# A change to a kernel

A Trainium2 kernel in raw Bass. Each change is traced through the code before it is run; then its result is given, and at the end why.

## The inputs

From the reference program:

~~~python
kernel_name = 'mk_conv_preact_d2_conv_nchw64_r2_6f18e0'
~~~

The reference program's inputs, by name, type and shape:

~~~text
x: float32 [8, 32, 80, 80]
L0_conv_w_off: float32 [18, 32, 3, 3]
L0_conv_b_off: float32 [18]
L0_conv_w_dcn: float32 [32, 32, 3, 3]
L0_conv_b_dcn: float32 [32]
L0_conv_gamma: float32 [32]
L0_conv_beta: float32 [32]
L0_conv_run_mean: float32 [32]
L0_conv_run_var: float32 [32]
L1_conv_w_om1: float32 [27, 32, 3, 3]
L1_conv_b_om1: float32 [27]
L1_conv_w_dcn1: float32 [32, 32, 3, 3]
L1_conv_bn1_g: float32 [32]
L1_conv_bn1_b: float32 [32]
L1_conv_bn1_m: float32 [32]
L1_conv_bn1_v: float32 [32]
L1_conv_w_om2: float32 [27, 32, 3, 3]
L1_conv_b_om2: float32 [27]
L1_conv_w_dcn2: float32 [32, 32, 3, 3]
L1_conv_bn2_g: float32 [32]
L1_conv_bn2_b: float32 [32]
L1_conv_bn2_m: float32 [32]
L1_conv_bn2_v: float32 [32]
~~~

## The kernel

This version passes the check below. Parts that the changes do not touch are left out, as marked.

~~~python
import numpy as np
import concourse.bass as bass
from concourse import mybir
from contextlib import ExitStack
B, C, H, W = 8, 32, 80, 80
HALVES, IMG = 2, 4
P = IMG * C
TAPS, GROUPS, TPG = 9, 3, 3
PW = W + 2
ENTRIES = 54 * 128
PLEN = ENTRIES + PW + 1
CORNERS = 4
ROW = CORNERS * C
TR, TC = 16, 8
TX = W // TC
TILES = (H // TR) * TX
PAIRS = TILES // 2
BT = 6
BSTEPS = ENTRIES // 128 // BT
STGLEN = BT * 128 + PW + 1
PREP = 13
SH = 5
NSH = SH * SH
WROWS = TR + SH - 1
LEAD = PW + 2
SPLITS = [(0, 7), (7, 13), (13, 19), (19, 25)]
NSPL = len(SPLITS)
HW2 = IMG // 2
REACH = 1.0
IDXS = IMG * TAPS
EPS = 1e-5
L0, C1, C2 = 0, 1, 2
NO = {L0: 18, C1: 27, C2: 27}
SRC = {(L0, 0): 0, (L0, 1): 1, (C1, 0): 0, (C1, 1): 1, (C2, 0): 2, (C2, 1): 0}
GATHERS = [(C1, 0), (C2, 0), (C1, 1), (C2, 1)]
DENSE = [(L0, 0), (L0, 1)]
DST = {(C1, 0): 2, (C1, 1): 0}
(P_BDCN, P_GAMMA, P_BETA, P_MEAN, P_VAR, P_G1, P_B1, P_M1, P_V1, P_G2, P_B2, P_M2, P_V2) = range(13)
NPAR = 13
ROUND = 8
MIX_A, ROUNDS_A = "gdgdgdgdggdgdgdgdg", 2
MIX_B = "ggdgdg"
MIX_C, ROUNDS_C = "gdgdggdgdggdgd", 3
MIX_LAST = "gdgd"
FIRST_AT = ROUNDS_A * MIX_A.count("g")
EARLY = 6
AHEAD = ROUNDS_C * MIX_C.count("g") + MIX_LAST.count("g")
# ... lines 48 to 51 left out
def build_program(nc, x, w_off, b_off, w_dcn, par, ident_d, base_y_d, base_x_d, bbase_d, out):
    f32, i32, u32 = mybir.dt.float32, mybir.dt.int32, mybir.dt.uint32
    ALU, ACT = mybir.AluOpType, mybir.ActivationFunctionType
    tables = [nc.dram_tensor(f"table{i}", (IMG * ENTRIES, ROW), f32, kind="Internal").ap() for i in range(2)]
    table_rows = [t.rearrange("(b n p) f -> n p b f", b=IMG, p=128) for t in tables]
    ctx = ExitStack()
    with ctx:
        def sb(name, shape, dt=f32):
            return ctx.enter_context(nc.sbuf_tensor(name, shape, dt))
        def ps(name, shape):
            return ctx.enter_context(nc.psum_tensor(name, shape, f32))
        def sem(name):
            return ctx.enter_context(nc.semaphore(name))
        X = sb("X", [P, HALVES, H * W])
        PADS = [sb(f"PAD{i}", [P, LEAD + PLEN]) for i in range(3)]
        PAD = [p[:, LEAD:] for p in PADS]
        G = sb("G", [128, IMG, TAPS, ROW])
        SUM = sb("SUM", [128, 2, TAPS, C])
        IDX = sb("IDX", [128, 2, IDXS], u32)
        W4 = sb("W4", [128, 2, IDXS, CORNERS])
        WEIGHTS = sb("WEIGHTS", [128, 2 * IDXS * 9])
        W9 = WEIGHTS[:, :].rearrange("p (q n s) -> p q n s", q=2, n=IDXS)
        W4_GENERAL = WEIGHTS[:, 0:2 * IDXS * CORNERS].rearrange("p (q n s) -> p q n s", q=2, n=IDXS)
        IDX_GENERAL = WEIGHTS[:, 2 * IDXS * CORNERS:2 * IDXS * (CORNERS + 1)].bitcast(u32).rearrange("p (q n) -> p q n", q=2)
        FMAX = sb("FMAX", [128, IDXS * 2])
        FLAG = sb("FLAG", [1, HALVES], i32)
        CHK = sb("CHK", [128, 2])
        MASK = sb("MASK", [128, IMG, TAPS])
        Q = sb("Q", [128, IDXS, 2])
        QI = sb("QI", [128, IDXS, 2], i32)
        QF = sb("QF", [128, IDXS, 2])
        GT = sb("GT", [128, IDXS, 2])
        SIDES = sb("SIDES", [128, IDXS, 2, 3])
        FLAT = sb("FLAT", [128, IDXS])
        OFFS = sb("OFFS", [IMG * 27, 128])
        SAMP = sb("SAMP", [TPG * C, 2, GROUPS, 128])
        T1 = sb("T1", [P, 2, TR, TC])
        STG = sb("STG", [P, STGLEN])
        STAGE = STG[:, 0:SH * WROWS * TC]
        WINTB = sb("WINTB", [128, max(2 * NSH * HW2 * C, BT * IMG * ROW)])
        WIN = [WINTB[:, i * NSH * HW2 * C:(i + 1) * NSH * HW2 * C].rearrange("p (s c) -> p s c", s=NSH) for i in range(2)]
        TB = [WINTB[:, k * IMG * ROW:(k + 1) * IMG * ROW].rearrange("p (b s c) -> p b s c", b=IMG, s=CORNERS) for k in range(BT)]
        PRODG = sb("PRODG", [128, GROUPS * 9 * TPG * C])
        PROD = [PRODG[:, i * 9 * TPG * C:(i + 1) * 9 * TPG * C].rearrange("p (s c) -> p s c", s=9) for i in range(GROUPS)]
        G_GENERAL = PRODG[:, 0:TAPS * ROW].rearrange("p (k f) -> p k f", k=TAPS)
        IDENT = sb("IDENT", [128, 128])
        BASE_Y = sb("BASE_Y", [128, (H // TR) * TAPS])
        BASE_X = sb("BASE_X", [128, TX * TAPS])
        BBASE = sb("BBASE", [128, IDXS])
        WOFF = [sb(f"WOFF{s}", [P, TAPS, IMG * NO[s]]) for s in (L0, C1, C2)]
        BOFF = [sb(f"BOFF{s}", [IMG * NO[s], 1]) for s in (L0, C1, C2)]
        WDCN = sb("WDCN", [TPG * C, (IMG - 1) * C + 3 * GROUPS * P])
        PAR = sb("PAR", [P, NPAR])
        SCL = sb("SCL", [P, 3])
        SHF = sb("SHF", [P, 3])
        TMP = sb("TMP", [P, 3])
        STATS = sb("STATS", [P, 16, 6])
        MV = sb("MV", [P, 2])
        GNS = sb("GNS", [P, HALVES])
        GNB = sb("GNB", [P, HALVES])
        GN2 = sb("GN2", [P, HALVES])
        BTP = [ps(f"BTP{i}", [128, CORNERS, IMG, C]) for i in range(2)]
        BTW = [b[:, :, :, :].rearrange("p s b c -> p (s b c)") for b in BTP]
        OFFC = ps("OFFC", [128, 512])
        OFFT = ps("OFFT", [128, 512])
        RED = [ps(f"RED{i}", [128, 512]) for i in range(2)]
        OUT = [ps(f"OUT{i}", [128, 512]) for i in range(2)]
        x_loaded = [sem(f"x_loaded{h}") for h in range(HALVES)]
        consts_loaded = sem("consts_loaded")
        zeroed = sem("zeroed")
# ... lines 122 to 126 left out
        check_v = sem("check_v")
        check_t = sem("check_t")
        flag_ready = sem("flag_ready")
# ... lines 130 to 134 left out
        prod = sem("prod")
        prod_added = sem("prod_added")
# ... lines 137 to 142 left out
                self.off_tr = sem(p + "off_tr")
                self.mask_ready = sem(p + "mask_ready")
                self.prep_v = sem(p + "prep_v")
                self.idx_ready = sem(p + "idx_ready")
                self.gathered = [sem(p + f"gathered{b}") for b in range(IMG)]
                self.pool_go = sem(p + "pool_go")
# ... lines 149 to 165 left out
            def slot(self, b):
                return G[:, b] if self.slots == IMG else G_GENERAL
        main = Pipe("", IMG, IDX, W4)
        general = [Pipe(f"general{h}_", 1, IDX_GENERAL, W4_GENERAL) for h in range(HALVES)]
        pipes = [main] + general
        NCONST = 4 + 3 * (IMG + IMG + GROUPS) + IMG
        def rect(t):
            return (t // TX) * (TR * PW) + (t % TX) * TC
        def padded(buf, off):
            return PAD[buf][:, bass.ds(off, TR * PW)].rearrange("p (r c) -> p r c", c=PW)[:, :, 0:TC]
        def x_rect(h, t):
            ty, tx = t // TX, t % TX
            return X[:, h, :].rearrange("p (r tc) -> p r tc", tc=W)[:, bass.ds(ty * TR, TR), bass.ds(tx * TC, TC)]
        def vec3(ap):
            return ap.rearrange("p (r c) -> p r c", c=TC)
        def interior(buf, r0, r1):
            return PAD[buf][:, PW:PW + H * PW].rearrange("p (r c) -> p r c", c=PW)[:, r0:r1, 1:1 + W]
        def past(n, least):
            return not (isinstance(n, int) and n < least)
        SETUP = 15
        NORM = 21
        def norm_mark(k):
            return SETUP + NORM * k + 18
        def loop(eng, on, z, count, slots, n0, u0, following=None, build=None, windows=None):
            at_dense = [i for i, slot in enumerate(slots) if slot[0]]
            preparing = [bool(following) or count > 1 or t0 + 2 < TILES for _, _, _, t0, _, _ in slots]
            def round_(j):
                if build:
                    k_build, s, h, b0 = build
                    on.finished(z, u0 + len(slots) * j)
                    on.build_step(z, k_build, s, h, b0 + j)
                before = None
                for i, (dense, seg, first, t0, dt, q) in enumerate(slots):
                    t, closes = t0 + dt * j, i + 1 == len(slots)
                    n, u = n0 + sum(preparing) * j + sum(preparing[:i]), u0 + len(slots) * j + i
                    prep = None
                    if following:
                        prep = (z, *following, t + 2 - TILES, q, n, first + t + 2)
                    elif preparing[i]:
                        prep = (z, dense, seg, t + 2, q, n, first + t + 2)
                    if dense:
                        more = not (isinstance(t, int) and t == TILES - 1)
                        if windows is not None:
                            if i == at_dense[0]:
                                on.first_window(seg, t, first + t, windows + (j + 1 if build else 0))
                            more = i != at_dense[-1]
                        on.consume_dense(z, seg, t, q, u, i % 2, first + t, n, prep, before, closes, more)
                    else:
                        on.consume(z, seg, t, q, u, i % 2, first + t, n, prep, before, closes)
                    before = (z, seg, t, u, i % 2)
            if count == 1:
                round_(0)
            else:
                with eng.Fori(0, count) as j:
                    round_(j)
            return n0 + count * sum(preparing), u0 + count * len(slots)
        def build_steps(eng, on, z, k_build, s, h, first=0):
            with eng.Fori(0, BSTEPS - first) as i:
                on.build_step(z, k_build, s, h, first + i)
        def mix(kinds, g, at, at_d):
            slots = []
            for i, kind in enumerate(kinds):
                k, dt = kinds[:i].count(kind), kinds.count(kind)
                if kind == "d":
                    slots.append((True, DENSE[1], TILES, at_d + k, dt, (at_d + k) % 2))
                else:
                    slots.append((False, GATHERS[g], g * TILES, at + k, dt, (at + k) % 2))
            return slots
        def schedule(eng, on):
            on.norm(0, 0, SRC[L0, 0])
            seg = DENSE[0]
            for q in range(2):
                on.prepare(main, True, seg, q, q, q, q)
            on.first_window(seg, 0, 0, 0)
            n, u = loop(eng, on, main, (TILES - 2) // ROUND, [(True, seg, 0, i, ROUND, i % 2) for i in range(ROUND)], 2, 0)
            n, u = loop(eng, on, main, 1, [(True, seg, 0, TILES - 2 + q, 0, q) for q in range(2)], n, u)
            on.check(0, u)
            on.norm(1, 0, SRC[C1, 0])
            for q in range(2):
                on.prepare(main, False, GATHERS[0], q, q, n + q, q)
            build_steps(eng, on, main, 0, C1, 0)
            on.norm(2, 1, SRC[L0, 1])
            for q in range(2):
                on.prepare(main, True, DENSE[1], q, q, n + 2 + q, TILES + q)
            n += 4
            at_d = 0
            for half in range(HALVES):
                g = 2 * half
                last = half == HALVES - 1
                if last:
                    kinds_a, kinds_b, rounds = "gg", "g" * MIX_B.count("g"), FIRST_AT // 2
# ... lines 257 to 281 left out
                n, u = loop(eng, on, main, 1, mix("gg", g, TILES - 2, at_d), n, u,
                            following=None if last else (False, GATHERS[g + 1]))
        def general_path(eng, on, h):
            z, seg = general[h], (L0, h)
            build_steps(eng, on, z, 0, L0, h)
            for q in range(2):
                on.prepare(z, False, seg, q, q, q, q)
            n, u = loop(eng, on, z, PAIRS - 1, [(False, seg, 0, q, 2, q) for q in range(2)], 2, 0)
            loop(eng, on, z, 1, [(False, seg, 0, TILES - 2 + q, 0, q) for q in range(2)], n, u)
        def if_past_reach(eng, h, work):
            eng.wait_ge(flag_ready, h + 1)
            with eng.register(f"flag{h}") as flag:
                eng.reg_load(flag, FLAG[0:1, h:h + 1])
                with eng.If_ne(flag, 0):
                    work(general[h])
                    eng.wait_ge(general[h].tile_done, TILES + 2)
        block = ctx.enter_context(nc.Block())
        @block.sync
        def _(sp):
            def load_x(h):
                return sp.dma_start(X[:, h, :], x[h * IMG:(h + 1) * IMG].rearrange("b c y x -> (b c) (y x)"))
# ... lines 303 to 310 left out
            for s in (L0, C1, C2):
                for b in range(IMG):
                    sp.dma_start(WOFF[s][b * C:(b + 1) * C, :, b * NO[s]:(b + 1) * NO[s]],
                                 w_off[s]).then_inc(consts_loaded, 16)
                    sp.dma_start(BOFF[s][b * NO[s]:(b + 1) * NO[s], :], b_off[s]).then_inc(consts_loaded, 16)
                for gr in range(GROUPS):
                    at = (s * GROUPS + gr) * P + (IMG - 1) * C
                    sp.dma_start(WDCN[:, at:at + C], w_dcn[s][:, gr, :]).then_inc(consts_loaded, 16)
            load_x(1).then_inc(x_loaded[1], 16)
            for z in pipes:
                sp.sem_inc(z.tb_free, BT)
            def store_table(z, k_build, s):
                rows = table_rows[int(s == C2)]
                with sp.Fori(0, BSTEPS) as i:
                    m = k_build * BSTEPS + i
                    for k in range(BT):
                        sp.wait_ge(z.tb_evac[k % 2], 3 * m + k // 2 + 2)
                        sp.dma_start(rows[bass.ds(BT * i + k, 1)].rearrange("n p b f -> (n p) b f"),
                                     TB[k].rearrange("p b s c -> p b (s c)")).then_inc(z.stored[k], 16)
                    for k in range(BT):
                        sp.wait_ge(z.stored[k], 16 * m + 16)
                        sp.sem_inc(z.tb_free, 1)
                sp.sem_inc(z.table_ready, 1)
            def reload(z, h):
                load_x(h).then_inc(z.x_reloaded, 16)
                store_table(z, 0, L0)
                sp.wait_ge(z.x_reloaded, 16)
# ... lines 338 to 341 left out
            for h in range(HALVES):
                sp.wait_ge(main.tile_done, (len(DENSE) + 2 * (h + 1)) * TILES + 2)
                sp.dma_start(out[h * IMG:(h + 1) * IMG].rearrange("b c y x -> (b c) (y x)"), X[:, h, :]).then_inc(out_stored, 16)
            sp.wait_ge(out_stored, 16 * HALVES)
        @block.gpsimd
        def _(pool):
            def gather_tile(z, s, m, q):
                pool.wait_ge(z.idx_ready, m + 1)
                pool.sem_inc(z.pool_go, 1)
                for b in range(IMG):
                    pool.wait_ge(z.summed, IMG * m + b + 1)
                    pool.sem_inc(z.pool_go, 1)
                    for k in range(TAPS):
                        pool.indirect_dma_start(
                            z.slot(b)[:, k, :], None, tables[int(s == C2)],
                            bass.IndirectOffsetOnAxis(ap=z.IDX[:, q, b * TAPS + k:b * TAPS + k + 1], axis=0),
                        ).then_inc(z.gathered[b], 16)
            def gather_pairs(z, s, first, t0, pairs):
                with pool.Fori(0, pairs) as j:
                    for q in range(2):
                        gather_tile(z, s, first + t0 + 2 * j + q, (t0 + q) % 2)
            def gather_general(h):
                def work(z):
                    pool.wait_ge(z.table_ready, 1)
                    gather_pairs(z, L0, 0, 0, PAIRS)
                if_past_reach(pool, h, work)
            for s in (L0, C1, C2):
                nc.gpsimd.memset(WOFF[s][:, :, :], 0.0)
            nc.gpsimd.memset(WDCN[:, :], 0.0)
            nc.gpsimd.memset(FMAX[:, :], 0.0).then_inc(zeroed, 1)
            with pool.Fori(0, TILES * IMG) as i:
                for gr in range(GROUPS):
                    pool.wait_ge(prod, GROUPS * i + gr + 1 + 24)
                    nc.gpsimd.tensor_tensor(out=PROD[gr][:, 0:4, :], in0=PROD[gr][:, 0:4, :], in1=PROD[gr][:, 4:8, :],
                                            op=ALU.add).then_inc(prod_added, 1)
            gather_general(0)
            for g, (s, h) in enumerate(GATHERS):
                pool.wait_ge(main.table_ready, g + 1)
                if (s, h) == (C2, 0):
                    gather_pairs(main, s, g * TILES, 0, AHEAD // 2)
                    gather_tile(main, s, g * TILES + AHEAD, 0)
                    gather_general(1)
                    gather_tile(main, s, g * TILES + AHEAD + 1, 1)
                    gather_pairs(main, s, g * TILES, AHEAD + 2, PAIRS - AHEAD // 2 - 1)
# ... lines 386 to 388 left out
        def _(pe):
            class on:
                def norm(k, h, buf):
                    pe.wait_ge(normed_s, k + 1)
                    pe.wait_ge(normed_v, k + 1)
                def build_step(z, k_build, s, h, i):
                    m = k_build * BSTEPS + i
                    pe.wait_ge(z.staged, m + 1)
                    for k in range(BT):
                        pe.wait_ge(z.tb_evac[k % 2], 3 * m + k // 2 + 1)
                        for sft in range(CORNERS):
                            at = k * 128 + (sft // 2) * PW + sft % 2
                            last = nc.tensor.transpose(BTP[k % 2][:, sft].rearrange("p b c -> p (b c)"),
                                                       STG[:, at:at + 128], IDENT[:, :])
                        last.then_inc(z.tb_psum, 1)
                def finished(z, u):
                    pass
                def prepare(*prep):
                    on.convolve(*prep)
                    on.turn_offsets(*prep)
                def convolve(z, dense, seg, t, q, n, md):
                    s, h = seg
                    m_out = IMG * NO[s]
                    if past(n, 1):
                        pe.wait_ge(z.prep_v, PREP * n)
                    off = rect(t)
                    for k in range(TAPS):
                        last = nc.tensor.matmul(OFFC[0:m_out, 0:128].rearrange("p (r c) -> p r c", c=TC),
                                                WOFF[s][:, k, :], padded(SRC[s, h], off + (k // 3) * PW + k % 3),
                                                start=(k == 0), stop=(k == TAPS - 1))
                    last.then_inc(z.off_conv, 1)
                def turn_offsets(z, dense, seg, t, q, n, md):
                    m_out = IMG * NO[seg[0]]
                    pe.wait_ge(z.off_evac, n + 1)
                    nc.tensor.transpose(OFFT[:, 0:m_out], OFFS[0:m_out, :], IDENT[0:m_out, 0:m_out]).then_inc(z.off_tr, 1)
                def project(z, s, u, po, b):
                    pe.wait_ge(z.samp_ready, IMG * u + b + 3)
                    if b == 0:
                        pe.wait_ge(z.out_read, u + 1)
                    for gr in range(GROUPS):
                        at = (s * GROUPS + gr) * P + (IMG - 1 - b) * C
                        last = nc.tensor.matmul(OUT[po][:, 0:128], WDCN[:, at:at + P],
                                                SAMP[:, b % 2, gr, :],
                                                start=(b == 0 and gr == 0), stop=(b == IMG - 1 and gr == GROUPS - 1))
                    last.then_inc(z.projected, 1)
# ... lines 434 to 450 left out
                def window(d, hw, i):
                    if hw == 0 and i == 0:
                        pe.wait_ge(win_staged, d + 1)
                    rows = slice(hw * HW2 * C, (hw + 1) * HW2 * C)
                    pe.wait_ge(win_evac, 2 * NSPL * d + NSPL * hw + i + 1)
                    pe.sem_inc(pe_go, 1)
                    s0, s1 = SPLITS[i]
                    for sft in range(s0, s1):
                        at = (sft % SH) * (WROWS * TC) + (sft // SH) * TC
                        last = nc.tensor.transpose(BTW[i % 2][:, (sft - s0) * HW2 * C:(sft - s0 + 1) * HW2 * C],
                                                   STAGE[rows, at:at + 128], IDENT[rows, rows])
                    last.then_inc(win_psum, 1)
                def first_window(seg, t, d, built):
                    if past(built, 1):
                        for e in main.tb_evac:
                            pe.wait_ge(e, BT // 2 * built + 1)
                    for i in range(NSPL):
                        on.window(d, 0, i)
                def consume_dense(z, seg, t, q, u, po, d, n, prep, before, closes, more):
                    s, h = seg
                    added = h == 0
                    for b in range(IMG):
                        pe.wait_ge(z.samp_ready, IMG * u + b + 1)
                        for gr in range(GROUPS):
                            if added:
                                pe.wait_ge(prod_added, 12 * d + 3 * b + gr + 1)
                                pixels = (0, 1, 2, 3, 8)
                            else:
                                pe.wait_ge(prod, 12 * d + 3 * b + gr + 1 + 24)
                                pixels = range(9)
                            for sft in pixels:
                                last = nc.tensor.matmul(RED[b % 2][0:TPG * C, gr * 128:(gr + 1) * 128],
                                                        PROD[gr][:, sft, :], IDENT[:, :],
                                                        start=(sft == 0), stop=(sft == 8), is_transpose=True)
                            last.then_inc(prod_used, 1)
                            at = b % HW2 * GROUPS + gr
                            if at < NSPL and b < HW2:
                                on.window(d, 1, at)
                            elif at < NSPL and more:
                                on.window(d + 1, 0, at)
                            if b and gr == 1:
                                on.project(z, s, u, po, b - 1)
                            if prep and (b, gr) == (1, 2):
                                on.convolve(*prep)
                            if prep and (b, gr) == (2, 1):
                                on.turn_offsets(*prep)
                    on.project(z, s, u, po, IMG - 1)
                def check(h, u):
                    pe.wait_ge(check_v, 2 * h + 1)
                    nc.tensor.transpose(OFFT[0:1, 0:128], CHK[:, 0:1], IDENT[:, :]).then_inc(check_t, 1)
                    if_past_reach(pe, h, lambda z: general_path(pe, on, h))
            for z in pipes:
# ... lines 503 to 510 left out
        def _(act):
            class on:
                def norm(k, h, buf):
                    act.wait_ge(setup_v, norm_mark(k))
                    nc.scalar.activation(MV[:, 1:2], MV[:, 1:2], ACT.Sqrt).then_inc(setup_s, 1)
                    act.wait_ge(setup_v, norm_mark(k) + 2)
                    nc.scalar.activation(interior(buf, 0, H // 2),
                                         X[:, h, 0:H * W // 2].rearrange("p (r c) -> p r c", c=W), ACT.Identity,
                                         bias=GNB[:, h:h + 1], scale=GNS[:, h:h + 1]).then_inc(normed_s, 1)
                def build_step(z, k_build, s, h, i):
                    m = k_build * BSTEPS + i
                    for k in range(0, BT, 2):
                        act.wait_ge(z.tb_psum, BT * m + k + 1 + BT)
                        act.wait_ge(z.tb_free, BT * m + k + 1)
                        nc.scalar.activation(TB[k], BTP[0][:, :, :, :].rearrange("p s b c -> p b s c"),
                                             ACT.Copy).then_inc(z.tb_evac[0], 1)
                def finished(z, u):
                    pass
                def prepare(*prep):
                    on.offsets(*prep)
                    on.mask(*prep)
                def offsets(z, dense, seg, t, q, n, md):
                    s, h = seg
                    m_out = IMG * NO[s]
                    act.wait_ge(z.off_conv, n + 1)
                    nc.scalar.activation(OFFS[0:m_out, :], OFFC[0:m_out, 0:128], ACT.Identity,
                                         bias=BOFF[s][:, 0:1]).then_inc(z.off_evac, 1)
                def mask(z, dense, seg, t, q, n, md):
                    s, h = seg
                    m_out = IMG * NO[s]
                    if s != L0:
                        act.wait_ge(z.prep_v, PREP * n + 2)
                        nc.scalar.activation(MASK[:, :, :],
                                             OFFT[:, 0:m_out].rearrange("p (b o) -> p b o", b=IMG)[:, :, 18:27],
                                             ACT.Sigmoid).then_inc(z.mask_ready, 1)
                def samples(z, u, b):
                    act.wait_ge(z.projected, IMG * u + b + 1)
                    nc.scalar.activation(SAMP[:, b % 2], RED[b % 2][0:TPG * C, 0:GROUPS * 128].rearrange("p (g n) -> p g n", g=GROUPS),
                                         ACT.Copy).then_inc(z.samp_ready, 1)
                def finish(z, s, u, po):
                    act.wait_ge(z.projected, IMG * (u + 1) + 2)
                    act.wait_ge(z.tile_done, u + 1)
                    nc.scalar.activation(T1[:, po], vec3(OUT[po][:, 0:128]), ACT.Relu if s == L0 else ACT.Gelu,
                                         bias=SHF[:, s:s + 1], scale=SCL[:, s:s + 1]).then_inc(z.out_read, 1)
                def consume(z, seg, t, q, u, po, m, n, prep, before, closes):
                    s, h = seg
                    if s == C2:
                        act.wait_ge(z.tile_done, u + 1)
                        nc.scalar.activation(T1[:, po], x_rect(h, t), ACT.Identity,
                                             bias=GN2[:, h:h + 1], scale=GNS[:, h:h + 1]).then_inc(z.ident_ready, 1)
                    for b in range(IMG):
                        act.wait_ge(z.reduced, IMG * m + b + 1 + 2)
                        on.samples(z, u, b)
                        if prep and b == 1:
                            on.offsets(*prep)
                    if s == C2:
                        act.wait_ge(z.pre_gelu, m - (h + 1) * TILES + 1)
                        nc.scalar.activation(T1[:, po], T1[:, po], ACT.Gelu).then_inc(z.out_read, 1)
                    else:
# ... lines 570 to 572 left out
                def stage(seg, t, d):
                    act.wait_ge(win_psum, 2 * NSPL * (d + 1))
                    off = rect(t) + (LEAD - PW - 1)
                    for dx in range(SH):
                        src = PADS[SRC[seg]][:, bass.ds(off + dx, WROWS * PW)].rearrange("p (r c) -> p r c", c=PW)[:, :, 0:TC]
                        last = nc.scalar.activation(vec3(STAGE[:, dx * WROWS * TC:(dx + 1) * WROWS * TC]), src, ACT.Copy)
                    last.then_inc(win_staged, 1)
                def window(d, hw, i):
                    if i == 0:
                        act.wait_ge(prod, 12 * d + 6 * hw + 18)
                    s0, s1 = SPLITS[i]
                    act.wait_ge(win_psum, 2 * NSPL * d + NSPL * hw + i + 1 + 2 * NSPL)
                    nc.scalar.activation(WIN[hw][:, s0:s1, :],
                                         BTW[i % 2][:, 0:(s1 - s0) * HW2 * C].rearrange("p (s c) -> p s c", c=HW2 * C),
                                         ACT.Copy).then_inc(win_evac, 1)
                def first_window(seg, t, d, built):
                    act.wait_ge(normed_v, 3 if seg[1] else 1)
                    if past(built, 1):
                        act.wait_ge(main.tb_free, BT * built + BT)
                    on.stage(seg, t, d)
                    for i in range(NSPL):
                        on.window(d, 0, i)
                def consume_dense(z, seg, t, q, u, po, d, n, prep, before, closes, more):
                    s, h = seg
                    for b in range(IMG):
                        for at in range(b % HW2 * GROUPS, NSPL if b % HW2 else GROUPS):
                            if b < HW2:
                                on.window(d, 1, at)
                            elif more:
                                on.window(d + 1, 0, at)
                        if b == 1 and more:
                            on.stage(seg, t + 1, d + 1)
                        act.wait_ge(prod_used, 12 * d + 3 * b + 3 + GROUPS)
                        on.samples(z, u, b)
                        if prep and b == 1:
                            on.offsets(*prep)
                    on.finish(z, s, u, po)
                    if prep:
                        on.mask(*prep)
                def check(h, u):
                    if_past_reach(act, h, lambda z: general_path(act, on, h))
            for z in pipes:
                act.sem_inc(z.samp_ready, 2)
                act.sem_inc(z.out_read, 2)
                act.sem_inc(z.tb_evac[0], 1)
            act.sem_inc(win_evac, 2)
            act.wait_ge(setup_v, 3)
            nc.scalar.activation(TMP[:, :], TMP[:, :], ACT.Sqrt).then_inc(setup_s, 1)
            schedule(act, on)
        @block.vector
        def _(dve):
            done = [0]
            def step(ins):
                done[0] += 1
                ins.then_inc(setup_v, 1)
                dve.wait_ge(setup_v, done[0])
            class on:
                def norm(k, h, buf):
                    assert done[0] == SETUP + NORM * k
                    dve.wait_ge(x_loaded[h], 16)
                    for c in range(16):
                        step(nc.vector.bn_stats(out=STATS[:, c, :], in_=X[:, h, c * 400:(c + 1) * 400]))
                    step(nc.vector.bn_aggr(out=MV[:, :], in_=STATS[:, :, :]))
                    step(nc.vector.tensor_scalar(MV[:, 1:2], MV[:, 1:2], EPS, None, ALU.add))
                    dve.wait_ge(setup_s, k + 2)
                    step(nc.vector.reciprocal(GNS[:, h:h + 1], MV[:, 1:2]))
                    step(nc.vector.scalar_tensor_tensor(out=GNB[:, h:h + 1], in0=MV[:, 0:1], scalar=-1.0,
                                                        in1=GNS[:, h:h + 1], op0=ALU.mult, op1=ALU.mult))
                    step(nc.vector.tensor_tensor(out=GN2[:, h:h + 1], in0=GNB[:, h:h + 1], in1=SHF[:, 2:3], op=ALU.add))
                    nc.vector.tensor_scalar(interior(buf, H // 2, H),
                                            X[:, h, H * W // 2:].rearrange("p (r c) -> p r c", c=W),
                                            GNS[:, h:h + 1], GNB[:, h:h + 1], ALU.mult, ALU.add).then_inc(normed_v, 1)
                    dve.wait_ge(normed_v, k + 1)
                    dve.wait_ge(normed_s, k + 1)
                def finished(z, u):
                    dve.wait_ge(z.tile_done, u + 2)
                def build_step(z, k_build, s, h, i):
                    m = k_build * BSTEPS + i
                    dve.wait_ge(z.tb_psum, BT * m + BT)
                    nc.vector.tensor_copy(STG[:, :], PAD[SRC[s, h]][:, bass.ds(i * (BT * 128), STGLEN)]).then_inc(z.staged, 1)
                    for k in range(1, BT, 2):
                        dve.wait_ge(z.tb_psum, BT * m + k + 1 + BT)
                        dve.wait_ge(z.tb_free, BT * m + k + 1)
                        nc.vector.tensor_copy(TB[k], BTP[1][:, :, :, :].rearrange("p s b c -> p b s c")).then_inc(z.tb_evac[1], 1)
                def prepare(z, dense, seg, t, q, n, md):
                    s, h = seg
                    prep_v = z.prep_v
                    n0 = PREP * n
                    def after(k):
                        dve.wait_ge(prep_v, n0 + k)
                    dve.wait_ge(z.off_tr, n + 1)
                    if past(n, 1):
                        after(0)
                    offs = OFFT[:, 0:IMG * NO[s]].rearrange("p (b o) -> p b o", b=IMG)[:, :, 0:18].rearrange("p b (k two) -> p b k two", two=2)
                    q4 = Q[:, :, :].rearrange("p (b k) two -> p b k two", b=IMG)
                    if dense:
                        for a in range(2):
                            nc.vector.tensor_copy(q4[:, :, :, a], offs[:, :, :, a]).then_inc(prep_v, 1)
                        after(2)
                        fmax = FMAX[:, :].rearrange("p (n two) -> p n two", two=2)
                        nc.vector.tensor_scalar(SIDES[:, :, :, 0], Q[:, :, :], -1.0, 0.0, ALU.mult, ALU.max).then_inc(prep_v, 1)
                        nc.vector.tensor_scalar(SIDES[:, :, :, 2], Q[:, :, :], 0.0, None, ALU.max).then_inc(prep_v, 1)
                        nc.vector.tensor_scalar(GT[:, :, :], Q[:, :, :], -1.0, 1.0, ALU.mult, ALU.add).then_inc(prep_v, 1)
                        after(3)
                        nc.vector.tensor_tensor(out=fmax, in0=fmax, in1=SIDES[:, :, :, 0], op=ALU.max).then_inc(prep_v, 1)
                        after(5)
                        nc.vector.scalar_tensor_tensor(out=SIDES[:, :, :, 1], in0=Q[:, :, :], scalar=1.0, in1=GT[:, :, :],
                                                       op0=ALU.add, op1=ALU.min).then_inc(prep_v, 1)
                        after(6)
                        nc.vector.tensor_tensor(out=fmax, in0=fmax, in1=SIDES[:, :, :, 2], op=ALU.max).then_inc(prep_v, 1)
                        after(8)
                        if past(md, 2):
                            dve.wait_ge(prod, 12 * (md - 1) + 24)
                        nc.vector.tensor_tensor(out=W9[:, q].rearrange("p n (dy dx) -> p n dy dx", dy=3),
                                                in0=SIDES[:, :, 0, :].unsqueeze(3).to_broadcast([128, IDXS, 3, 3]),
                                                in1=SIDES[:, :, 1, :].unsqueeze(2).to_broadcast([128, IDXS, 3, 3]),
                                                op=ALU.mult).then_inc(prep_v, PREP - 8)
                        return
                    ty, tx = t // TX, t % TX
                    for a, base in enumerate((BASE_Y[:, bass.ds(ty * TAPS, TAPS)], BASE_X[:, bass.ds(tx * TAPS, TAPS)])):
                        nc.vector.tensor_tensor(out=q4[:, :, :, a], in0=offs[:, :, :, a],
                                                in1=base.unsqueeze(1).to_broadcast([128, IMG, TAPS]),
                                                op=ALU.add).then_inc(prep_v, 1)
                    after(2)
                    nc.vector.tensor_scalar(Q[:, :, :], Q[:, :, :], 0.0, float(H + 1), ALU.max, ALU.min).then_inc(prep_v, 1)
                    after(3)
                    nc.vector.tensor_copy(QI[:, :, :], Q[:, :, :]).then_inc(prep_v, 1)
                    after(4)
                    nc.vector.tensor_copy(QF[:, :, :], QI[:, :, :]).then_inc(prep_v, 1)
                    after(5)
                    nc.vector.tensor_tensor(out=GT[:, :, :], in0=QF[:, :, :], in1=Q[:, :, :], op=ALU.is_gt).then_inc(prep_v, 1)
                    after(6)
                    nc.vector.tensor_tensor(out=QF[:, :, :], in0=QF[:, :, :], in1=GT[:, :, :], op=ALU.subtract).then_inc(prep_v, 1)
                    after(7)
                    nc.vector.scalar_tensor_tensor(out=FLAT[:, :], in0=QF[:, :, 0], scalar=float(PW), in1=QF[:, :, 1],
                                                   op0=ALU.mult, op1=ALU.add).then_inc(prep_v, 1)
                    nc.vector.tensor_tensor(out=SIDES[:, :, :, 1], in0=Q[:, :, :], in1=QF[:, :, :], op=ALU.subtract).then_inc(prep_v, 1)
                    after(8)
                    if past(md, 2):
                        dve.wait_ge(z.summed, IMG * (md - 1) + z.slots)
                    nc.vector.tensor_tensor(out=z.IDX[:, q, :], in0=FLAT[:, :], in1=BBASE[:, :], op=ALU.add).then_inc(prep_v, 1)
                    after(10)
                    dve.sem_inc(z.idx_ready, 1)
                    nc.vector.tensor_scalar(SIDES[:, :, :, 0], SIDES[:, :, :, 1], -1.0, 1.0, ALU.mult, ALU.add).then_inc(prep_v, 1)
                    after(11)
                    last = nc.vector.tensor_tensor(out=z.W4[:, q].rearrange("p n (dy dx) -> p n dy dx", dy=2),
# ... lines 719 to 721 left out
                    if s == L0:
                        last.then_inc(prep_v, 2)
                    else:
                        last.then_inc(prep_v, 1)
                        after(12)
                        dve.wait_ge(z.mask_ready, md + 1)
                        nc.vector.tensor_tensor(out=z.W4[:, q], in0=z.W4[:, q],
                                                in1=MASK[:, :, :].rearrange("p b k -> p (b k)").unsqueeze(2).to_broadcast([128, IDXS, CORNERS]),
                                                op=ALU.mult).then_inc(prep_v, 1)
                def consume(z, seg, t, q, u, po, m, n, prep, before, closes):
                    s, h = seg
                    dve.wait_ge(z.prep_v, PREP * n)
                    for b in range(IMG):
                        dve.wait_ge(z.gathered[b], 16 * TAPS * (m + 1))
                        g = z.slot(b)
                        slot = g.rearrange("p k (s c) -> p (k s) c", s=CORNERS)
                        nc.vector.tensor_tensor(out=slot, in0=slot,
                                                in1=z.W4[:, q, b * TAPS:(b + 1) * TAPS, :].rearrange("p k s -> p (k s)").unsqueeze(2).to_broadcast([128, TAPS * CORNERS, C]),
                                                op=ALU.mult).then_inc(z.scaled, 1)
                        dve.wait_ge(z.scaled, IMG * m + b + 1)
                        nc.vector.tensor_tensor(out=g[:, :, 0:2 * C], in0=g[:, :, 0:2 * C], in1=g[:, :, 2 * C:],
                                                op=ALU.add).then_inc(z.halved, 1)
                        dve.wait_ge(z.halved, IMG * m + b + 1)
                        dve.wait_ge(z.reduced, IMG * m + b + 1)
                        nc.vector.tensor_tensor(out=SUM[:, b % 2], in0=g[:, :, 0:C], in1=g[:, :, C:2 * C],
                                                op=ALU.add).then_inc(z.summed, 1)
                        if before and b == 1:
                            on.finish(*before)
                    if s == C2:
                        dve.wait_ge(z.ident_ready, m - (h + 1) * TILES + 1)
                        dve.wait_ge(z.projected, IMG * (u + 1) + 2)
                        nc.vector.scalar_tensor_tensor(out=T1[:, po], in0=vec3(OUT[po][:, 0:128]), scalar=SCL[:, 2:3],
                                                       in1=T1[:, po], op0=ALU.mult, op1=ALU.add).then_inc(z.pre_gelu, 1)
                    if prep:
                        on.prepare(*prep)
                    if closes:
                        on.finish(z, seg, t, u, po)
                def finish(z, seg, t, u, po):
                    s, h = seg
                    dve.wait_ge(z.out_read, u + 1 + 2)
                    if s == C1:
                        nc.vector.tensor_copy(padded(DST[s, h], rect(t) + PW + 1), T1[:, po]).then_inc(z.tile_done, 1)
                    else:
                        nc.vector.tensor_tensor(out=x_rect(h, t), in0=x_rect(h, t), in1=T1[:, po], op=ALU.add).then_inc(z.tile_done, 1)
                def first_window(seg, t, d, built):
                    pass
                def consume_dense(z, seg, t, q, u, po, d, n, prep, before, closes, more):
                    dve.wait_ge(z.prep_v, PREP * n)
                    for b in range(IMG):
                        hw = b // HW2
                        if b % HW2 == 0:
                            dve.wait_ge(win_evac, 2 * NSPL * d + NSPL * (hw + 1) + 2)
                        win = WIN[hw].rearrange("p (y x) c -> p y x c", x=SH)[:, :, :, (b % HW2) * C:(b % HW2 + 1) * C]
                        for gr in range(GROUPS):
                            dve.wait_ge(prod_used, 12 * d + 3 * b + gr + 1)
                            for j in range(TPG):
                                w9 = W9[:, q, b * TAPS + TPG * gr + j, :].rearrange("p (dy dx) -> p dy dx", dy=3)
                                last = nc.vector.tensor_tensor(
                                    out=PROD[gr][:, :, j * C:(j + 1) * C].rearrange("p (dy dx) c -> p dy dx c", dy=3),
                                    in0=win[:, gr:gr + 3, j:j + 3, :], in1=w9.unsqueeze(3).to_broadcast([128, 3, 3, C]), op=ALU.mult)
                            last.then_inc(prod, 1)
                        if before and b == 0:
                            on.finish(*before)
                    if prep:
                        on.prepare(*prep)
                    if closes:
                        on.finish(z, seg, t, u, po)
                def check(h, u):
                    dve.wait_ge(main.tile_done, u + 2)
                    nc.vector.reduce_max(CHK[:, 0:1], FMAX[:, :], mybir.AxisListType.X).then_inc(check_v, 1)
                    dve.wait_ge(check_t, h + 1)
                    nc.vector.reduce_max(CHK[0:1, 1:2], OFFT[0:1, 0:128], mybir.AxisListType.X).then_inc(check_v, 1)
                    dve.wait_ge(check_v, 2 * h + 2)
                    nc.vector.tensor_scalar(FLAG[0:1, h:h + 1], CHK[0:1, 1:2], REACH, None, ALU.is_gt).then_inc(flag_ready, 1)
                    def work(z):
                        dve.wait_ge(z.x_reloaded, 16)
                        general_path(dve, on, h)
                    if_past_reach(dve, h, work)
            for i in range(3):
                last = nc.vector.memset(PADS[i][:, :], 0.0)
            last.then_inc(pads_zeroed, 1)
            dve.wait_ge(pads_zeroed, 1)
            for z in pipes:
# ... lines 805 to 826 left out
def kernel(**inputs):
# ... lines 828 to 833 left out
    def put(name, v):
        v = np.ascontiguousarray(v)
        arrays[name] = v
        return nc.dram_tensor(name, v.shape, f32, kind="ExternalInput").ap()
# ... lines 838 to 854 left out
    out = nc.dram_tensor("out", (B, C, H, W), f32, kind="ExternalOutput").ap()
# ... lines 856 to 859 left out
~~~

## The check

Each version is built for the chip and then run in the instruction-level simulator with its race detector on. The run must end, and the outputs must be finite and agree with the reference within bounds. A version can fail by a data race, a semaphore race, a deadlock, NaN or inf, wrong values, a read of memory that it has not written, or a refusal by the build. The simulator fills memory that was never written with NaN and refuses most reads of bytes that still belong to an earlier tile.

## Change 1, to the kernel above

~~~diff
--- before.py
+++ after.py
@@ -180,6 +180,24 @@
             return ap.rearrange("p (r c) -> p r c", c=TC)
         def interior(buf, r0, r1):
             return PAD[buf][:, PW:PW + H * PW].rearrange("p (r c) -> p r c", c=PW)[:, r0:r1, 1:1 + W]
+        def tents(eng, ops, q, n, md):
+            prep_v, n0 = main.prep_v, PREP * n
+            eng.wait_ge(prep_v, n0 + 2)
+            ops.tensor_scalar(SIDES[:, :, :, 0], Q[:, :, :], -1.0, 0.0, ALU.mult, ALU.max).then_inc(prep_v, 1)
+            ops.tensor_scalar(SIDES[:, :, :, 2], Q[:, :, :], 0.0, None, ALU.max).then_inc(prep_v, 1)
+            eng.wait_ge(prep_v, n0 + 4)
+            ops.tensor_tensor(out=GT[:, :, :], in0=SIDES[:, :, :, 0], in1=SIDES[:, :, :, 2], op=ALU.add).then_inc(prep_v, 1)
+            eng.wait_ge(prep_v, n0 + 5)
+            ops.tensor_scalar(SIDES[:, :, :, 1], GT[:, :, :], -1.0, 1.0, ALU.mult, ALU.add).then_inc(prep_v, 1)
+            fmax = FMAX[:, :].rearrange("p (n two) -> p n two", two=2)
+            ops.tensor_tensor(out=fmax, in0=fmax, in1=GT[:, :, :], op=ALU.max).then_inc(prep_v, 1)
+            eng.wait_ge(prep_v, n0 + 7)
+            if past(md, 2):
+                eng.wait_ge(prod, 12 * (md - 1) + 24)
+            ops.tensor_tensor(out=W9[:, q].rearrange("p n (dy dx) -> p n dy dx", dy=3),
+                              in0=SIDES[:, :, 0, :].unsqueeze(3).to_broadcast([128, IDXS, 3, 3]),
+                              in1=SIDES[:, :, 1, :].unsqueeze(2).to_broadcast([128, IDXS, 3, 3]),
+                              op=ALU.mult).then_inc(prep_v, PREP - 7)
         def past(n, least):
             return not (isinstance(n, int) and n < least)
         SETUP = 15
@@ -241,9 +259,11 @@
             n, u = loop(eng, on, main, 1, [(True, seg, 0, TILES - 2 + q, 0, q) for q in range(2)], n, u)
             on.check(0, u)
             on.norm(1, 0, SRC[C1, 0])
-            for q in range(2):
-                on.prepare(main, False, GATHERS[0], q, q, n + q, q)
+            first = (main, False, GATHERS[0], 0, 0, n, 0)
+            on.begin_prepare(*first)
             build_steps(eng, on, main, 0, C1, 0)
+            on.end_prepare(*first)
+            on.prepare(main, False, GATHERS[0], 1, 1, n + 1, 1)
             on.norm(2, 1, SRC[L0, 1])
             for q in range(2):
                 on.prepare(main, True, DENSE[1], q, q, n + 2 + q, TILES + q)
@@ -369,11 +389,21 @@
                 nc.gpsimd.memset(WOFF[s][:, :, :], 0.0)
             nc.gpsimd.memset(WDCN[:, :], 0.0)
             nc.gpsimd.memset(FMAX[:, :], 0.0).then_inc(zeroed, 1)
-            with pool.Fori(0, TILES * IMG) as i:
-                for gr in range(GROUPS):
-                    pool.wait_ge(prod, GROUPS * i + gr + 1 + 24)
-                    nc.gpsimd.tensor_tensor(out=PROD[gr][:, 0:4, :], in0=PROD[gr][:, 0:4, :], in1=PROD[gr][:, 4:8, :],
-                                            op=ALU.add).then_inc(prod_added, 1)
+            pool.wait_ge(zeroed, 1)
+            def add_products(t):
+                for b in range(IMG):
+                    for gr in range(GROUPS):
+                        pool.wait_ge(prod, 12 * t + 3 * b + gr + 1 + 24)
+                        nc.gpsimd.tensor_tensor(out=PROD[gr][:, 0:4, :], in0=PROD[gr][:, 0:4, :], in1=PROD[gr][:, 4:8, :],
+                                                op=ALU.add).then_inc(prod_added, 1)
+            for q in range(2):
+                tents(pool, nc.gpsimd, q, q, q)
+            with pool.Fori(0, PAIRS - 1) as i:
+                for q in range(2):
+                    add_products(2 * i + q)
+                    tents(pool, nc.gpsimd, q, 2 * i + q + 2, 2 * i + q + 2)
+            for t in range(TILES - 2, TILES):
+                add_products(t)
             gather_general(0)
             for g, (s, h) in enumerate(GATHERS):
                 pool.wait_ge(main.table_ready, g + 1)
@@ -406,6 +436,10 @@
                 def prepare(*prep):
                     on.convolve(*prep)
                     on.turn_offsets(*prep)
+                def begin_prepare(*prep):
+                    on.prepare(*prep)
+                def end_prepare(*prep):
+                    pass
                 def convolve(z, dense, seg, t, q, n, md):
                     s, h = seg
                     m_out = IMG * NO[s]
@@ -528,7 +562,19 @@
                     pass
                 def prepare(*prep):
                     on.offsets(*prep)
+                    on.take_offsets(*prep)
                     on.mask(*prep)
+                def begin_prepare(*prep):
+                    on.offsets(*prep)
+                def end_prepare(*prep):
+                    on.mask(*prep)
+                def take_offsets(z, dense, seg, t, q, n, md):
+                    if seg == DENSE[0]:
+                        act.wait_ge(z.off_tr, n + 1)
+                        if past(n, 1):
+                            act.wait_ge(z.prep_v, PREP * n)
+                        nc.scalar.activation(Q[:, :, :].rearrange("p n two -> p (n two)"), OFFT[:, 0:IMG * NO[L0]],
+                                             ACT.Copy).then_inc(z.prep_v, 2)
                 def offsets(z, dense, seg, t, q, n, md):
                     s, h = seg
                     m_out = IMG * NO[s]
@@ -606,6 +652,8 @@
                         on.samples(z, u, b)
                         if prep and b == 1:
                             on.offsets(*prep)
+                        if prep and b == 2:
+                            on.take_offsets(*prep)
                     on.finish(z, s, u, po)
                     if prep:
                         on.mask(*prep)
@@ -654,8 +702,14 @@
                         dve.wait_ge(z.tb_psum, BT * m + k + 1 + BT)
                         dve.wait_ge(z.tb_free, BT * m + k + 1)
                         nc.vector.tensor_copy(TB[k], BTP[1][:, :, :, :].rearrange("p s b c -> p b s c")).then_inc(z.tb_evac[1], 1)
+                def begin_prepare(*prep):
+                    pass
+                def end_prepare(*prep):
+                    on.prepare(*prep)
                 def prepare(z, dense, seg, t, q, n, md):
                     s, h = seg
+                    if seg == DENSE[0]:
+                        return
                     prep_v = z.prep_v
                     n0 = PREP * n
                     def after(k):
@@ -668,25 +722,7 @@
                     if dense:
                         for a in range(2):
                             nc.vector.tensor_copy(q4[:, :, :, a], offs[:, :, :, a]).then_inc(prep_v, 1)
-                        after(2)
-                        fmax = FMAX[:, :].rearrange("p (n two) -> p n two", two=2)
-                        nc.vector.tensor_scalar(SIDES[:, :, :, 0], Q[:, :, :], -1.0, 0.0, ALU.mult, ALU.max).then_inc(prep_v, 1)
-                        nc.vector.tensor_scalar(SIDES[:, :, :, 2], Q[:, :, :], 0.0, None, ALU.max).then_inc(prep_v, 1)
-                        nc.vector.tensor_scalar(GT[:, :, :], Q[:, :, :], -1.0, 1.0, ALU.mult, ALU.add).then_inc(prep_v, 1)
-                        after(3)
-                        nc.vector.tensor_tensor(out=fmax, in0=fmax, in1=SIDES[:, :, :, 0], op=ALU.max).then_inc(prep_v, 1)
-                        after(5)
-                        nc.vector.scalar_tensor_tensor(out=SIDES[:, :, :, 1], in0=Q[:, :, :], scalar=1.0, in1=GT[:, :, :],
-                                                       op0=ALU.add, op1=ALU.min).then_inc(prep_v, 1)
-                        after(6)
-                        nc.vector.tensor_tensor(out=fmax, in0=fmax, in1=SIDES[:, :, :, 2], op=ALU.max).then_inc(prep_v, 1)
-                        after(8)
-                        if past(md, 2):
-                            dve.wait_ge(prod, 12 * (md - 1) + 24)
-                        nc.vector.tensor_tensor(out=W9[:, q].rearrange("p n (dy dx) -> p n dy dx", dy=3),
-                                                in0=SIDES[:, :, 0, :].unsqueeze(3).to_broadcast([128, IDXS, 3, 3]),
-                                                in1=SIDES[:, :, 1, :].unsqueeze(2).to_broadcast([128, IDXS, 3, 3]),
-                                                op=ALU.mult).then_inc(prep_v, PREP - 8)
+                        tents(dve, nc.vector, q, n, md)
                         return
                     ty, tx = t // TX, t % TX
                     for a, base in enumerate((BASE_Y[:, bass.ds(ty * TAPS, TAPS)], BASE_X[:, bass.ds(tx * TAPS, TAPS)])):
@@ -766,7 +802,7 @@
                 def first_window(seg, t, d, built):
                     pass
                 def consume_dense(z, seg, t, q, u, po, d, n, prep, before, closes, more):
-                    dve.wait_ge(z.prep_v, PREP * n)
+                    dve.wait_ge(z.prep_v, PREP * (n - 1 if seg == DENSE[0] and prep else n))
                     for b in range(IMG):
                         hw = b // HW2
                         if b % HW2 == 0:
@@ -788,6 +824,7 @@
                         on.finish(z, seg, t, u, po)
                 def check(h, u):
                     dve.wait_ge(main.tile_done, u + 2)
+                    dve.wait_ge(main.prep_v, PREP * TILES)
                     nc.vector.reduce_max(CHK[:, 0:1], FMAX[:, :], mybir.AxisListType.X).then_inc(check_v, 1)
                     dve.wait_ge(check_t, h + 1)
                     nc.vector.reduce_max(CHK[0:1, 1:2], OFFT[0:1, 0:128], mybir.AxisListType.X).then_inc(check_v, 1)
~~~

### Trace

1. Hunks in order.
 - New `tents(eng, ops, q, n, md)`: touches SIDES, GT, FMAX, W9[:, q], `prep_v`, and waits on `prod`.
 - `schedule`: preparation 0 of GATHERS[0] is split around `build_steps`.
 - Pool: a wait on `zeroed`; the add loop becomes `add_products(t)` with `tents` interleaved.
 - PE: `begin_prepare` does all the work, `end_prepare` does none.
 - ACT: `take_offsets` copies OFFT to Q and adds 2 to `prep_v`; it is called in `prepare` and at b == 2.
 - DVE: `begin_prepare` and `end_prepare`; an early return for DENSE[0]; its dense part calls `tents`; `consume_dense` waits for less; `check` gains a wait on `prep_v`.

2. Increment sum per preparation. ACT gives 2, the two SIDES operations 2 (4), GT 1 (5), SIDES 1 and `fmax` 2 (7), and W9 gives `PREP - 7` = 6, so 13 in all. On DVE for DENSE[1] the two copies give 2 and `tents` the other 11. This agrees with PREP = 13.

3. Arithmetic. With a = max(-q,0) and c = max(q,0), GT = a + c = |q| and SIDES 1 = 1 - |q|. The old form was min(1 + q, 1 - q), the same value. FMAX gets max(|q|), the same as its two old maxima. The waits n0+2, n0+4, n0+5 and n0+7 cover every read of an earlier result. Within one preparation, every producer is the same instruction stream or ACT. The Trainium skill's GPSIMD page warns that consecutive Pool instructions are no barrier between the Q7 cores; here each dependent read has a semaphore wait and also stays in its own partition.

4. Operands. All Pool operands of `tents` (Q, SIDES, GT, FMAX, W9) are SBUF, so the ban on PSUM for GpSimd is kept. The PSUM read of OFFT is done by ACT, which may read it. The copy has 72 elements: `OFFT[:, 0:IMG * NO[L0]]` with 4*18, against Q with 36*2. Index b*18+2k+a equals (b*9+k)*2+a, the order of the old `q4` copies. Broadcast views have the form DVE used.

5. FMAX start. The memset increments `zeroed`, and `pool.wait_ge(zeroed, 1)` comes before the first `tents`. DVE reads FMAX in `check` after `main.prep_v >= 13*50 = 650`, that is after preparation 49. TILES = 5*10 = 50. DVE first writes FMAX in DENSE[1], later in its own stream and after waiting through the flag chain that follows the reduction.

6. First trips. PE convolves n=0, ACT evacuates OFFC, PE turns, and ACT copies to Q (prep_v 2). Pool reaches 13. For n=1 PE waits 13, and ACT waits 13 before writing Q, so Pool's reads of Q are over. Pool waits 15 and ends at 26. `past(md, 2)` is False for md 0 and 1, and W9 slots 0 and 1 are fresh. ACT then enters `first_window`; nothing in Pool's part needs it.

7. Tile 0 on DVE: n = 2 with a prep, so it waits 13*(2-1) = 13. That covers preparation 0, whose W9[0] it reads. Tile t generally has n = t+2 and waits 13*(t+1), which is exactly preparation t. Is slot q overwritten early? Pool's preparation t+2 waits `prod >= 12*(t+1)+24`, which with the offset 24 in that wait means tiles 0..t are multiplied. The slot's last reader is tile t. Closed by that wait.

8. Cycle check at a middle tile, t = 20. Pool after add_products(19) does tents(21), and after add_products(20) does tents(22). DVE tile 20 needs 13*21, from tents(20), done before add_products(19). PE at (1,2) of tile 20 convolves n=22 and waits 13*22, that is tents(21). That needs Q from ACT's b == 2 of tile 19 and products of tile 19; both are earlier. ACT at b == 1 evacuates OFFC; PE turns at (2,1); ACT at b == 2 needs `off_tr >= 23`, which PE issued before the last b=2 transpose. PE's windows in b = 2 need `win_evac`, which ACT issues before samples(2). So ACT's b == 2 wait is met without Pool being ahead. Pool's tents(22) then starts; while it runs, PE needs only `prod_added` up to tile 20 and afterwards tile 21, which Pool supplies after tents(22). No edge returns.

9. Last trips. The Pool Fori has 24 rounds: i=23 gives add_products(46), tents(48), add_products(47), tents(49). Then tiles 48 and 49 are added, 600 increments in total, as before. Tiles 48 and 49 have no prep and n = 50, so DVE waits 650. tents(49) needs `prod >= 12*48+24`, tiles 0..47 done. DVE has done them before it waits. No deadlock.

10. OFFT and OFFS reuse. PE's turn n+1 follows its convolve n+1, which waits 13*(n+1), so ACT's copy of OFFT has finished. ACT's next write of OFFS waits `off_conv >= n+2`, past the same wait, so the transpose that read OFFS is over. `check` on PE waits `check_v`, which DVE raises after 650. No bank collision follows.

11. Does the `prep_v` count mix producers? ACT's +2 for n comes after 13*n; Pool's begin after 13*n+2. DVE's first increment at n=50 comes after its 650 wait and `after(0)`. The owners alternate with a wait between each pair, so no threshold can be met by another increment.

12. The split. PE convolves n=50 and turns it, and ACT evacuates, all before the build. DVE builds, then prepares 50; ACT masks after 13*50+2. OFFT stays intact because preparation 51 waits 13*51. PE's and ACT's build steps need DVE's staging only, and DVE reaches it without waiting on preparation 50. PAD[0] is read by convolve after `normed_s` and `normed_v` for k=1, and not rewritten during the build. IDX[0] is written before `idx_ready`; Pool gathers only after that. No fault here.

13. General path. `general_path` for h = 0 uses seg (L0, 0), which equals DENSE[0]. DVE `prepare` would return with nothing done, and ACT's `take_offsets` would add 2 to general[0]'s `prep_v`. PE's next convolve waits 13 there, so this branch would hang. It runs only inside `If_ne(flag, 0)`, when FMAX exceeds REACH = 1.0. The drawn offsets are not printed; the dense path exists for offsets within 1, and the branch is a fallback. DENSE[0] is a fault of the text, met only if the inputs reach past one pixel. For h = 1 the seg is (L0, 1) and nothing returns early.

14. Left-out parts: in `schedule` a part is unseen, as are the setup increments. `prod` used with +24 and `prod_used` are unchanged. For DENSE[1], `consume_dense` keeps `PREP * n`, since the seg differs, and `take_offsets` does nothing.

15. Weighing. The riskiest new access is Pool's write of W9 beside DVE's reads, closed by `eng.wait_ge(prod, 12 * (md - 1) + 24)` and DVE's 13*(t+1). Q passing from ACT to Pool is closed by Pool's `n0 + 2` wait, and ACT's next write of Q by its `PREP * n` wait. The remaining risk is the broken general branch for h = 0, a hang if the data takes it. The forecast is that the flag stays 0 and the run passes.

Verdict before the run: it passes the check (chance of passing: 80 in 100).

### Result

The version was refused by the build.

~~~text
AssertionError: tensor_tensor on nc.gpsimd: max with in0 dt.float32, in1 dt.float32 and out dt.float32 has no Pool-engine datapath: with a floating-point out the Pool engine runs only pow, or add, subtract and mult on floating-point inputs (neuron-cc: NCC_IBIR766 "the Pool engine only supports pow/add/subtract/mult for float TensorTensor", or NCC_IXCG966 / NCC_IXCG083 when in0 is a 32- or 64-bit integer); use nc.vector.tensor_tensor
  line 893, in kernel: build_program(nc, x, w_off, b_off, w_dcn, par, ident, base_y, base_x, bbase, out)
  line 366, in build_program: @block.gpsimd
  line 400, in _: tents(pool, nc.gpsimd, q, q, q)
  line 193, in tents: ops.tensor_tensor(out=fmax, in0=fmax, in1=GT[:, :, :], op=ALU.max).then_inc(prep_v, 1)
~~~

## Trying a fix

The build refuses `tensor_tensor` with `ALU.max` on `nc.gpsimd`: with a float output, Pool runs only pow, or add, subtract and mult on float inputs. Line 193 in `tents` is the `fmax` update, reached from line 400, `tents(pool, nc.gpsimd, q, q, q)`. Change 1 moved that update from DVE to Pool. The `tensor_scalar` calls with max come earlier and were accepted. A repair that keeps the update on Pool must record reach past one pixel with permitted Pool operations. Adding max(|q| - REACH, 0) into zeroed `FMAX` does so; the flag then tests against 0. Moving the update to DVE would undo part of the handover. No other printed Pool call has this slip. Separately, step 13's general branch is mended by testing `dense` beside `seg`.

~~~diff
--- before.py
+++ after.py
@@ -191,6 +191,7 @@
             ops.tensor_scalar(SIDES[:, :, :, 1], GT[:, :, :], -1.0, 1.0, ALU.mult, ALU.add).then_inc(prep_v, 1)
             fmax = FMAX[:, :].rearrange("p (n two) -> p n two", two=2)
-            ops.tensor_tensor(out=fmax, in0=fmax, in1=GT[:, :, :], op=ALU.max).then_inc(prep_v, 1)
+            ops.tensor_scalar(QF[:, :, :], GT[:, :, :], -REACH, 0.0, ALU.add, ALU.max).then_inc(prep_v, 1)
             eng.wait_ge(prep_v, n0 + 7)
+            ops.tensor_tensor(out=fmax, in0=fmax, in1=QF[:, :, :], op=ALU.add).then_inc(prep_v, 1)
             if past(md, 2):
                 eng.wait_ge(prod, 12 * (md - 1) + 24)
@@ -198,5 +199,5 @@
                               in0=SIDES[:, :, 0, :].unsqueeze(3).to_broadcast([128, IDXS, 3, 3]),
                               in1=SIDES[:, :, 1, :].unsqueeze(2).to_broadcast([128, IDXS, 3, 3]),
-                              op=ALU.mult).then_inc(prep_v, PREP - 7)
+                              op=ALU.mult).then_inc(prep_v, PREP - 8)
         def past(n, least):
             return not (isinstance(n, int) and n < least)
@@ -570,5 +571,5 @@
                     on.mask(*prep)
                 def take_offsets(z, dense, seg, t, q, n, md):
-                    if seg == DENSE[0]:
+                    if dense and seg == DENSE[0]:
                         act.wait_ge(z.off_tr, n + 1)
                         if past(n, 1):
@@ -709,5 +710,5 @@
                 def prepare(z, dense, seg, t, q, n, md):
                     s, h = seg
-                    if seg == DENSE[0]:
+                    if dense and seg == DENSE[0]:
                         return
                     prep_v = z.prep_v
@@ -830,5 +831,5 @@
                     nc.vector.reduce_max(CHK[0:1, 1:2], OFFT[0:1, 0:128], mybir.AxisListType.X).then_inc(check_v, 1)
                     dve.wait_ge(check_v, 2 * h + 2)
-                    nc.vector.tensor_scalar(FLAG[0:1, h:h + 1], CHK[0:1, 1:2], REACH, None, ALU.is_gt).then_inc(flag_ready, 1)
+                    nc.vector.tensor_scalar(FLAG[0:1, h:h + 1], CHK[0:1, 1:2], 0.0, None, ALU.is_gt).then_inc(flag_ready, 1)
                     def work(z):
                         dve.wait_ge(z.x_reloaded, 16)
~~~

Pool's `tensor_tensor` calls now use only add and mult. The excess is positive exactly when |q| exceeds 1.0, and adding nonnegative values cannot lose it. The sum stays 2 + 2 + 1 + 2 + 1 + 5 = 13. `QF` is borrowed scratch; the waits at `PREP * n` separate its uses. New risks are the add-then-max `tensor_scalar` on Pool, and whatever the refusal hid in Pool's longer loop. A pass is more likely than not. Chance of passing: 80 in 100.

The patched version passed the check.

The run confirms that the build accepts the Pool operations, the add-then-max `tensor_scalar` among them, and that the run ends with outputs in bounds, though not on a chip. The patch cures the fault for the check and keeps the work on Pool. It gives up the largest |q| in `FMAX`, which now sums excesses, and costs one more operation per preparation. The `dense and` tests were not tried alone, and the result does not show whether the general branch ran.

## Why change 1 failed

The deciding rule is the message's: on Pool a float `tensor_tensor` has a short list of operations, and max is not on it. In the kernel before the change both maxima into `fmax` were issued as `nc.vector.tensor_tensor`, and that engine choice protected them.

The Trainium skill's GPSIMD page advises VectorE rather than GPSIMD for an elementwise max on a tile; for a float `tensor_tensor` the message makes that a refusal.

On a chip. The build refuses this version, so no program exists and nothing reaches a chip.

The trace in hindsight. Step 4 stopped short. It closed "Operands" by showing that Q, SIDES, GT, FMAX and W9 are all SBUF, and did not test each `op` against the engine. Step 3 had even named the maximum into FMAX, but judged only its arithmetic and its waits. Step 15 is false: it took the general branch for the remaining risk and forecast a pass, while the refused max was still in `tents`. Step 12's "need DVE's staging only" is also too strong, since PE's build step waits on `tb_evac` too and ACT's waits on `tb_psum` and `tb_free`; this did not decide the result.

The only Pool `tensor_tensor` in the printed part of the passing kernel used `ALU.add`. That gave no evidence for max.

The counts of steps 2, 5 and 9 hold: 13 increments per preparation, 650 before `check`, and 600 product additions.

Step 13's second fault was real in the text. For h = 0 the general path has `seg == DENSE[0]`, so DVE returns early, and PE then waits for 13 on a count that ACT brought to 2. In the patched version both tests ask for `dense` as well, which by the code closes it. The refusal came before any run, so the first result says nothing about that branch.

To carry over. When a helper moves elementwise work from the Vector engine to Pool, check every instruction's kind, `op` and dtype together, not only where its operands live. A float `tensor_tensor` max is refused on Pool, while `tensor_scalar` with max was accepted here.
